# A change to a kernel

A Trainium2 kernel in raw Bass. Each change is traced through the code before it is run; then its result is given, and at the end why.

## The inputs

The reference program's inputs, by name, type and shape:

~~~text
x: float32 [2, 1024, 256]
ctx_1024: float32 [2, 77, 256]
L0_xattn_w_q: float32 [256, 256]
L0_xattn_w_k: float32 [256, 256]
L0_xattn_w_v: float32 [256, 256]
L0_xattn_w_o: float32 [256, 256]
L0_ffn_gate_w: float32 [8, 256]
L0_ffn_w1: float32 [8, 256, 256]
L0_ffn_w2: float32 [8, 256, 256]
L0_ffn_w3: float32 [8, 256, 256]
L0_ffn_sw1: float32 [256, 256]
L0_ffn_sw2: float32 [256, 256]
L0_ffn_sw3: float32 [256, 256]
L0_ffn_expert_bias: float32 [8]
~~~

## The kernel

This version passes the check below. Parts that the changes do not touch are left out, as marked.

~~~python
import numpy as np
import concourse.bass as bass
from concourse import mybir
F32 = mybir.dt.float32
F32R = mybir.dt.float32r
BF16 = mybir.dt.bfloat16
I32 = mybir.dt.int32
U32 = mybir.dt.uint32
ALU = mybir.AluOpType
ACT = mybir.ActivationFunctionType
AXX = mybir.AxisListType.X
P = 128
BATCH, SEQ, DIM = 2, 1024, 256
KEYS, HEADS = 77, 16
HD = DIM // HEADS
TOKENS = BATCH * SEQ
TILES = TOKENS // P
TILES_PER_BATCH = SEQ // P
KT = DIM // P
EXPERTS, TOPK = 8, 2
EPS = 1e-5
BANK = 512
HEADS_PER_BANK = 4
BANK_COLS = HEADS_PER_BANK * KEYS
HALF_COLS = HEADS * KEYS // 2
CHUNKS = -(-HEADS * KEYS // P)
WHOLE_CHUNKS, CHUNK_REST = divmod(HEADS * KEYS, P)
PCOLS = CHUNKS * P
VHEADS = 3
VN = CHUNKS * VHEADS
# ... lines 31 to 38 stand in the diff
EXPERT, SCORE, ID_EVEN, ID_ODD = DIM, DIM + 2, DIM + 4, DIM + 5
ROW = DIM + 6
ROW_BUFS = 8
LIST_BUFS = 4
RESULTS = TOPK * TOKENS
TILES_B = TOPK * TOKENS // P + EXPERTS - 1
PART = 512
PARTS = (EXPERTS + 1) * EW // PART
PART_ORDER = tuple(range(EXPERTS * EW // PART, PARTS)) + tuple(range(EXPERTS * EW // PART))
SHARED_PARTS = EW // PART
# ... lines 49 to 62 stand in the diff
    for g, (first, n) in enumerate(GROUPS):
        if first + n - 1 == t:
            return g
    return None
def placed_in(i):
    for g, (first, n) in enumerate(GROUPS):
# ... lines 69 to 71 left out
def group_of(t):
    return max(g for g, (first, _) in enumerate(GROUPS) if first <= t)
def shared_tile(n):
# ... lines 75 to 89 stand in the diff
    return t.rearrange("p (a b) -> p a b", a=a)
def layer_kernel(nc, x, xt, ctxt, wqt, wkt, wvt, wot, gatet, bias, wffn, out):
# ... lines 92 to 110 left out
    wq, attn, attn_t = attn_both[:, :], attn_both[:, 0:DIM], attn_both[:, DIM:2 * DIM]
    gate = sb("gate", KT * EXPERTS)
    bias_b = sb("bias_b", EXPERTS)
    w_stage = sb("w_stage", STAGES * PART)
    w_hi = sb("w_hi", (EXPERTS + 1) * EW, F32R)
    w_lo = sb("w_lo", (EXPERTS + 1) * EW, F32R)
    k_hi = sb("k_hi", BATCH * 2 * BANK_COLS, F32R)
    k_lo = sb("k_lo", BATCH * 2 * BANK_COLS, F32R)
    vals = sb("vals", BATCH * VN * HV)
    ident = sb("ident", P)
    mean_of = sb("mean_of", P)
# ... lines 122 to 125 left out
    silu_table = sb("silu_table", 1)
# ... lines 127 to 142 left out
    probs, probs_t = sb("probs", PCOLS), sb("probs_t", PCOLS)
# ... lines 144 to 148 left out
    mask_sum = sb("mask_sum", (len(GROUPS) + 1) * EXPERTS, BF16)
    dest = sb("dest", TILES * TOPK, I32)
    counts, counts_i = sb("counts", EXPERTS), sb("counts_i", EXPERTS, I32)
    over = sb("over", EXPERTS * TILES)
    n_tiles, end_tile = sb("n_tiles", EXPERTS), sb("end_tile", EXPERTS)
# ... lines 154 to 159 stand in the diff
    v_rows = v_rows0[:, :], act_s[:, 0:CHUNKS * HD]
    is_mine, shares = sb("is_mine", TOPK), sb("shares", TOPK)
    share, place = sb("share", TILES_B), sb("place", TILES_B, I32)
    list_rows = probs[:, 0:LIST_BUFS * ROW]
    y_rows = probs_t[:, 0:2 * DIM]
    passed = probs_t[:, 2 * DIM:2 * DIM + TILES_B * EXPERTS]
    passed_n = probs_t[:, 2 * DIM + TILES_B * EXPERTS:2 * DIM + 2 * TILES_B * EXPERTS]
    sum_tiles = w_hi[:, 0:TILES * TOPK * DIM].bitcast(F32).rearrange("p (t w) -> p t w", t=TILES)
# ... lines 168 to 174 stand in the diff
        "x0_in x1_in x2_in x3_in xt0_in xt1_in xt2_in xt3_in ctx_in wk_in wq_in wv_in wo_in gate_in bias_in "
        "w_in0 w_in1 w_in2 w_in3 split_hi split_lo "
        "filled masked pads_done k_ps k_high k_low k_masked head_rows v_ps v_out v_stored v_in0 v_in1 v_done "
        "mean_ps centred "
        "ln1_step rstd1_done q_ps q_high q_low s_ps maxed peak_ps peak_out shifted exped pt_ps pt_out "
# ... lines 180 to 188 stand in the diff
    links_of = [2 + 2 * n + 6 for _, n in GROUPS]
    links_before = [sum(links_of[:g]) for g in range(len(GROUPS))]
    with nc.Block() as block:
        @block.sync
        def _(sp):
# ... lines 194 to 202 left out
            sp.wait_ge(s["filled"], 17)
            for b in range(BATCH):
                to = v3(v_rows[b], CHUNKS)
# ... lines 206 to 212 left out
            for n, part in enumerate(PART_ORDER):
# ... lines 214 to 217 left out
                sp.dma_start(w_stage[:, cols(n % STAGES, PART)],
                             wffn[:, cols(part, PART)]).then_inc(w_in[n % STAGES], 16)
# ... lines 220 to 222 left out
            for e in range(EXPERTS):
                n_rows = sp.value_load(counts_i[0:1, e:e + 1], min_val=0, max_val=TOKENS)
                sp.dma_start(lists[bass.ds(n_rows + e * REGION, P), :], pad_rows[:, :]).then_inc(s["pad_out"], 16)
# ... lines 226 to 244 left out
                sp.dma_start(out_tiles[:, t:t + tiles, :], resid_tiles[:, t:t + tiles, :]).then_inc(s["c_out"], 16)
            sp.wait_ge(s["c_out"], 16 * len(SUM_GROUPS))
        @block.gpsimd
        def _(pool):
# ... lines 249 to 267 left out
            pool.tensor_tensor(head_mask[:, :], head_of[:, 0:HEADS_PER_BANK], head_of[:, HEADS_PER_BANK:],
                               ALU.add).then_inc(s["masked"], 1)
# ... lines 270 to 287 left out
            def norm_scale(t):
                pool.wait_ge(s["ln2_step"], 4 * (t + 1))
                pool.tensor_tensor(rstd2[:, t:t + 1], ve2[:, t:t + 1], minus_half[:, :],
                                   ALU.pow).then_inc(s["rstd2_done"], 1)
                pool.wait_ge(s["rstd2_done"], 2 * t + 1)
                pool.tensor_tensor(shift2[:, t:t + 1], minus_mean[:, t:t + 1], rstd2[:, t:t + 1],
                                   ALU.mult).then_inc(s["rstd2_done"], 1)
            def scatter(t):
                slot = t % ROW_BUFS
                pool.wait_ge(s["dest_done"], group_of(t) + 1)
                for k in range(TOPK):
                    n = t * TOPK + k
# ... lines 300 to 327 stand in the diff
            for j in range(TILES_B):
                par = j % 2
                pool.wait_ge(s["b_y"], j + 1)
# ... lines 331 to 336 stand in the diff
            act.dma_start(wq[:, :], wqt).then_inc(s["wq_in"], 16)
            act.dma_start(wv, wvt).then_inc(s["wv_in"], 16)
            act.dma_start(gate[:, :], gatet).then_inc(s["gate_in"], 16)
            act.dma_start(bias_b[:, :], bias.partition_broadcast(P)).then_inc(s["bias_in"], 16)
            def copied(to, source, ready, value, done):
                act.wait_ge(s[ready], value)
                act.activation(to, source, ACT.Copy).then_inc(s[done], 1)
# ... lines 344 to 348 left out
            def exponentials(i, g):
# ... lines 350 to 352 left out
                act.activation(v3(probs[:, cols(g, HALF_COLS)], 2),
                               v3(psum[:, 2 * g * BANK:2 * (g + 1) * BANK], 2)[:, :, 0:BANK_COLS],
# ... lines 355 to 361 stand in the diff
                    act.activation(w_hi[:, cols(PART_ORDER[n], PART)], w_stage[:, cols(n % STAGES, PART)],
                                   ACT.Copy).then_inc(s["split_hi"], 1)
            def tokens_t(t):
                copied(x2_t[:, cols(t)], r_b[:, 0:DIM], "t2_ps", t + 1, "t2_out")
            def logits(t):
                g = group_ending(t)
                if g is not None:
                    act.wait_ge(s["gate_ps"], t + 1)
                    n = GROUPS[g][1] * EXPERTS
                    act.activation(th[:, 0:n], r_b[:, LOGIT_COL:LOGIT_COL + n], ACT.Tanh,
                                   scale=0.5).then_inc(s["tanh_g"], 1)
            def normed_rows(t):
                slot = t % ROW_BUFS
                act.wait_ge(s["rstd2_done"], 2 * t + 2)
# ... lines 376 to 390 stand in the diff
                gates = hidden_b[n % 2][:, 0:DIM]
                if shared_tile(n) is not None:
                    act.activation(act_s[:, :], gates, ACT.Silu).then_inc(s["b_silu"], 1)
                else:
                    j = n - EARLY
                    act.wait_ge(s["b_meta"], j + 1)
# ... lines 397 to 406 stand in the diff
                    need(act, b_out[j % 2], (j - j % 2) * 8)
                    act.activation(y_rows[:, cols(j % 2)], y_b[:, 0:DIM], ACT.Copy,
                                   scale=share[:, j:j + 1]).then_inc(s["b_y"], 1)
            copied(q_hi[:, :], q_b[:, 0:DIM], "q_ps", 1, "q_high")
            copied(v_raw, o_b[0:KEYS, 0:BATCH * DIM], "v_ps", 1, "v_out")
            act.wait_ge(s["v_out"], 1)
# ... lines 413 to 451 stand in the diff
        @block.vector
        def _(dve):
            tt, stt, ts = dve.tensor_tensor, dve.scalar_tensor_tensor, dve.tensor_scalar
            def values(b):
                dve.wait_ge(s[f"v_in{b}"], 32)
                to = v3(vals[:, cols(b, VN * HV)], VN)
                source = v3(v_rows[b], CHUNKS)
# ... lines 459 to 461 left out
                dve.tensor_copy(to[:, :, HD:HV], val_mask[:, :].unsqueeze(2)).then_inc(s["v_done"], 1)
# ... lines 463 to 478 left out
            def stats_variance(t):
                dve.wait_ge(s["ln1_step"], 3 * t + 2)
                ts(ve1[:, t:t + 1], mv1[:, 2 * t + 1:2 * t + 2], EPS, None, ALU.add).then_inc(s["ln1_step"], 1)
            def residual(t):
                x1 = resid[:, cols(t)]
                dve.wait_ge(s["o_ps"], t + 1)
                tt(x1, x1, a_b[:, 0:DIM], ALU.add).then_inc(s["x1_done"], 1)
# ... lines 486 to 494 left out
            def divided(t):
                heads = v3(o_b[:, 0:HEADS * HV], HEADS)
                dve.wait_ge(s["pv_ps"], t + 1)
                dve.reciprocal(row_inv[:, :].unsqueeze(2), heads[:, :, HD:HV]).then_inc(s["inv_done"], 1)
                dve.wait_ge(s["inv_done"], t + 1)
                tt(v3(attn[:, :], HEADS), heads[:, :, 0:HD],
                   row_inv[:, :].unsqueeze(2).to_broadcast([P, HEADS, HD]), ALU.mult).then_inc(s["normed"], 1)
# ... lines 502 to 504 left out
            def route_choice(g):
                n, done, w = GROUPS[g][1], links_before[g], GROUPS[g][1] * EXPERTS
                step = s["route_step"]
                dve.wait_ge(s["tanh_g"], g + 1)
                if g == 0:
                    dve.wait_ge(s["bias_in"], 16)
                ts(score[:, 0:w], th[:, 0:w], 0.5, 0.5, ALU.mult, ALU.add).then_inc(step, 1)
                dve.wait_ge(step, done + 1)
                tt(v3(ranked[:, 0:w], n), v3(score[:, 0:w], n),
                   bias_b[:, :].unsqueeze(1).to_broadcast([P, n, EXPERTS]), ALU.add).then_inc(step, 1)
                dve.wait_ge(step, done + 2)
                for u in range(n):
                    dve.max(top8[:, cols(u, EXPERTS)], ranked[:, cols(u, EXPERTS)]).then_inc(step, 1)
                for u in range(n):
                    dve.wait_ge(step, done + 3 + u)
                    dve.max_index(top8_i[:, cols(u, EXPERTS)], top8[:, cols(u, EXPERTS)],
                                  ranked[:, cols(u, EXPERTS)]).then_inc(step, 1)
            def route_masks(g):
                first, n = GROUPS[g]
                slot, done, w = first % ROW_BUFS, links_before[g] + 2 + 2 * n, n * EXPERTS
# ... lines 525 to 535 left out
                dve.wait_ge(step, done + 2)
# ... lines 537 to 539 left out
                tt(v3(mask[:, first * EXPERTS:first * EXPERTS + w], n), hot[:, :, 0, :], hot[:, :, 1, :],
                   ALU.add).then_inc(step, 1)
                dve.wait_ge(step, done + 4)
                dve.tensor_reduce(meta[:, :, SCORE:SCORE + TOPK],
                                  picked[:, 0:2 * w].rearrange("p (t k e) -> p t k e", t=n, k=TOPK),
                                  axis=AXX, op=ALU.add).then_inc(step, 1)
                with nc.allow_low_precision(reason="counts of at most sixteen are exact in bf16"):
                    dve.tensor_reduce(mask_sum[:, cols(g + 1, EXPERTS)],
                                      mask[:, 0:first * EXPERTS + w].rearrange("p (t e) -> p e t", e=EXPERTS),
                                      axis=AXX, op=ALU.add).then_inc(step, 1)
            def ranks_picked(g):
                first, n = GROUPS[g]
                w = n * EXPERTS
                hot = onehot[:, 0:2 * w].rearrange("p (t k e) -> p t k e", t=n, k=TOPK)
                to = picked_r[:, 0:2 * w].rearrange("p (t k e) -> p t k e", t=n, k=TOPK)
                dve.wait_ge(s["rank_ps"], g + 1)
                tt(to, hot, v3(a_b[:, RANK_COL:RANK_COL + w], n).unsqueeze(2)
                   .to_broadcast([P, n, TOPK, EXPERTS]), ALU.mult).then_inc(s["rank_read"], 1)
            def placed(g):
                first, n = GROUPS[g]
                slot, w = first % ROW_BUFS, n * EXPERTS
                meta = rows[:, slot * ROW:(slot + n) * ROW].rearrange("p (t c) -> p t c", t=n)
                to = picked_r[:, 0:2 * w].rearrange("p (t k e) -> p t k e", t=n, k=TOPK)
                dve.tensor_copy(meta[:, :, EXPERT:EXPERT + TOPK], v3(chosen[:, 0:n * TOPK], n)).then_inc(s["place_step"], 1)
                dve.wait_ge(s["rank_read"], g + 1)
                dve.tensor_reduce(v3(ranks2[:, 0:n * TOPK], n), to, axis=AXX, op=ALU.add).then_inc(s["place_step"], 1)
                dve.tensor_copy(meta[:, :, ID_EVEN:ID_ODD + 1],
                                ids[:, first:first + n].unsqueeze(2).to_broadcast([P, n, 2])).then_inc(s["place_step"], 1)
                dve.wait_ge(s["place_step"], 4 * g + 3)
                stt(dest_f[:, 0:n * TOPK], chosen[:, 0:n * TOPK], float(REGION), ranks2[:, 0:n * TOPK],
                    ALU.mult, ALU.add).then_inc(s["place_step"], 1)
# ... lines 571 to 576 stand in the diff
            dve.wait_ge(s["head_rows"], 1)
            ts(v3(of_head[:, :], HEADS_PER_BANK), head_row[:, :].unsqueeze(2)
               .to_broadcast([P, HEADS_PER_BANK, KEYS]), -1.0, None, ALU.mult).then_inc(s["head_rows"], 1)
            dve.wait_ge(s["k_high"], 1)
            stt(k_raw_lo, r_b[:, 0:2 * BATCH * KEYS], float(HD) ** -0.5, k_raw_hi.bitcast(F32),
                ALU.mult, ALU.subtract).then_inc(s["k_low"], 1)
            dve.wait_ge(s["mean_ps"], 1)
            tt(v3(wq_c[:, :], KT), v3(wq[:, :], KT), a_b[:, 0:DIM].unsqueeze(1).to_broadcast([P, KT, DIM]),
               ALU.subtract).then_inc(s["centred"], 1)
# ... lines 586 to 592 left out
            for i in range(TILES):
# ... lines 594 to 597 left out
                dve.wait_ge(s["s_ps"], i + 1)
                if i == 0:
                    dve.wait_ge(s["filled"], 17)
# ... lines 601 to 618 left out
                if placing is not None:
                    placed(placing)
                g = group_ending(i - 4)
                if g is not None and GROUPS[g][1] == 4:
                    route_masks(g)
                g = group_ending(i - 3)
                if g is not None:
# ... lines 626 to 637 stand in the diff
                dve.wait_ge(s["b_silu"], n + 1)
                need(dve, s["b_ht_ps"], n - 1)
                to, up = hid[:, cols(par)], hidden_b[par][:, DIM:2 * DIM]
                if shared_tile(n) is not None:
                    tt(to, act_s[:, :], up, ALU.mult).then_inc(s["b_hid"], 1)
                else:
                    j = n - EARLY
                    stt(to, up, share[:, j:j + 1], act_s[:, :], ALU.mult, ALU.mult).then_inc(s["b_hid"], 1)
            def h_low(n):
                dve.wait_ge(s["b_h_high"], n + 1)
                tt(h_lo[:, :], ht_b[:, 0:DIM], h_hi[:, :].bitcast(F32), ALU.subtract).then_inc(s["b_h_low"], 1)
            def shared_added(n):
                dve.wait_ge(s["b_y_ps"], n + 1)
                acc = resid[:, cols(shared_tile(n))]
                tt(acc, acc, y_b[:, 0:DIM], ALU.add).then_inc(s["b_added"], 1)
# ... lines 653 to 658 left out
            def my_share(j):
# ... lines 660 to 664 left out
                tt(place[:, j:j + 1], list_rows[:, a:a + 1], is_mine[:, 1:2], ALU.add).then_inc(s["b_share"], 1)
                dve.wait_ge(s["b_share"], 2 * (j + 1))
                tt(share[:, j:j + 1], shares[:, 0:1], shares[:, 1:2], ALU.add).then_inc(s["b_meta"], 1)
            def step_b(n):
                h_low(n)
                m = n + 3
# ... lines 671 to 711 stand in the diff
            dve.tensor_copy(counts_i[:, :], r_b[:, COUNT_COL:COUNT_COL + EXPERTS]).then_inc(s["counted"], 1)
            dve.tensor_copy(counts[:, :], r_b[:, COUNT_COL:COUNT_COL + EXPERTS]).then_inc(table, 1)
            ranks_picked(last)
            placed(last)
# ... lines 716 to 720 left out
            dve.tensor_reduce(n_tiles[:, :], v3(over[:, :], EXPERTS), axis=AXX, op=ALU.add).then_inc(table, 1)
            dve.wait_ge(table, 3)
            dve.tensor_tensor_scan(end_tile[:, :], ones_e[:, :], n_tiles[:, :], 0.0,
                                   ALU.mult, ALU.add).then_inc(table, 1)
            dve.wait_ge(table, 4)
            tt(v3(passed, TILES_B), iota_j[:, :].unsqueeze(2).to_broadcast([P, TILES_B, EXPERTS]),
               end_tile[:, :].unsqueeze(1).to_broadcast([P, TILES_B, EXPERTS]), ALU.is_ge).then_inc(table, 1)
            step_b(4)
            dve.wait_ge(table, 5)
            dve.tensor_reduce(expert_f[:, :], v3(passed, TILES_B), axis=AXX, op=ALU.add).then_inc(table, 1)
            tt(v3(passed_n, TILES_B), v3(passed, TILES_B),
               n_tiles[:, :].unsqueeze(1).to_broadcast([P, TILES_B, EXPERTS]), ALU.mult).then_inc(table, 1)
            dve.wait_ge(table, 7)
            dve.tensor_reduce(before_f[:, :], v3(passed_n, TILES_B), axis=AXX, op=ALU.add).then_inc(table, 1)
            dve.wait_ge(table, 8)
            tt(row_f[:, :], iota_j[:, :], before_f[:, :], ALU.subtract).then_inc(table, 1)
# ... lines 737 to 739 left out
            stt(row_f[:, :], row_f[:, :], float(P), before_f[:, :], ALU.mult, ALU.add).then_inc(table, 1)
            dve.wait_ge(table, 11)
            ts(row_i[:, :], row_f[:, :], float(EXPERTS * REGION), None, ALU.min).then_inc(table, 1)
            ts(column_i[:, :], expert_f[:, :], float(EXPERTS - 1), float(EW), ALU.min, ALU.mult).then_inc(table, 1)
# ... lines 744 to 759 stand in the diff
            mm = pe.matmul
            def product(to, stationary, moving, start=True, stop=True, group=True):
                (ah, al), (bh, bl) = stationary, moving
                mm(to, ah, bl, start=start, stop=False, skip_group_check=not group)
                mm(to, al, bh, start=False, stop=False, skip_group_check=not group)
                return mm(to, ah, bh, start=False, stop=stop and group, skip_group_check=not group)
            def transposed(to, source):
                for kt in range(KT):
                    last = pe.transpose(to[:, cols(kt, P)], source[:, cols(kt, P)], ident[:, :])
                return last
            def values():
                pe.wait_ge(s["wv_in"], 16)
                for b in range(BATCH):
                    for kt in range(KT):
                        last = mm(o_b[0:KEYS, cols(b)], ctx_t[:, cols(kt * BATCH + b, KEYS)], wv[:, cols(kt)],
                                  start=kt == 0, stop=kt == KT - 1)
                last.then_inc(s["v_ps"], 1)
            def queries(t):
# ... lines 778 to 781 left out
                for half in range(2):
                    for kt in range(KT):
                        last = mm(q_b[:, cols(half, P)], wq_c[:, kt * DIM + half * P:kt * DIM + (half + 1) * P],
                                  x_t[:, t * DIM + kt * P:t * DIM + (kt + 1) * P], start=kt == 0, stop=kt == KT - 1)
                last.then_inc(s["q_ps"], 1)
# ... lines 787 to 796 stand in the diff
                        k = [v[band, cols(batch * 2 + half, BANK_COLS)] for v in (k_hi, k_lo)]
                        last = product(bank[2 * r + half][:, 0:BANK_COLS], q, k, group=False)
                last.then_inc(s["s_ps"], 1)
            def peaks(t):
                pe.wait_ge(s["maxed"], t + 1)
                pe.transpose(a_b[:, PEAK_COL:PEAK_COL + P], row_max[:, :], ident[:, :]).then_inc(s["peak_ps"], 1)
            def shifted(t):
# ... lines 804 to 806 left out
                for g in range(4):
                    tile = slice(32 * g, 32 * (g + 1))
                    last = mm(bank[g][:, 0:BANK_COLS], peak_t[tile, :], of_head[tile, :], start=False, stop=True,
                              skip_group_check=True)
# ... lines 811 to 817 stand in the diff
                batch = t // TILES_PER_BATCH
                if t % TILES_PER_BATCH == 0:
                    pe.wait_ge(s["v_done"], (VHEADS + 1) * (batch + 1))
                for c in range(lo, hi):
                    if c % 4 == 0:
                        pe.wait_ge(s["pt_out"], 3 * t + c // 4 + 1)
                    last = mm(o_b[:, head_base(c) * HV:(head_base(c) + VHEADS) * HV],
                              probs_t[:, cols(c, P)], vals[:, cols(batch * CHUNKS + c, VHEADS * HV)],
                              start=c == 0, stop=c == CHUNKS - 1, skip_group_check=True)
                if hi == CHUNKS:
                    last.then_inc(s["pv_ps"], 1)
            def attn_transposed(t):
                pe.wait_ge(s["normed"], t + 1)
                need(pe, s["x1_done"], t)
                transposed(a_b, attn).then_inc(s["at_ps"], 1)
            def projected(t):
                if t == 0:
                    pe.wait_ge(s["wo_in"], 16)
                pe.wait_ge(s["at_out"], t + 1)
                for kt in range(KT):
                    last = mm(a_b[:, 0:DIM], attn_t[:, cols(kt, P)], wo[:, cols(kt)],
                              start=kt == 0, stop=kt == KT - 1)
                last.then_inc(s["o_ps"], 1)
            def normed_transposed(t):
                pe.wait_ge(s["xn2_done"], t + 1)
                g = group_of(t)
                if GROUPS[g][0] == t:
                    need(pe, s["tanh_g"], g)
                slot = t % ROW_BUFS
                transposed(r_b, rows[:, slot * ROW:slot * ROW + DIM]).then_inc(s["t2_ps"], 1)
            def gates(t):
                if t == 0:
                    pe.wait_ge(s["gate_in"], 16)
                pe.wait_ge(s["t2_out"], t + 1)
                a = LOGIT_COL + (t - GROUPS[group_of(t)][0]) * EXPERTS
                for kt in range(KT):
                    last = mm(r_b[:, a:a + EXPERTS], x2_t[:, t * DIM + kt * P:t * DIM + (kt + 1) * P],
                              gate[:, cols(kt, EXPERTS)], start=kt == 0, stop=kt == KT - 1)
                last.then_inc(s["gate_ps"], 1)
            def ranks(g):
                first, n = GROUPS[g]
                pe.wait_ge(s["x1_done"], PROJECTED[g])
                need(pe, s["peak_out"], min(first + n + (5 if n == 4 else 4), TILES))
                w = n * EXPERTS
                pe.wait_ge(s["route_step"], links_before[g] + links_of[g])
                mm(a_b[:, RANK_COL:RANK_COL + w], upper[:, :], mask[:, first * EXPERTS:first * EXPERTS + w],
                   start=True, stop=False)
                if g:
                    mm(v3(a_b[:, RANK_COL:RANK_COL + w], n), ones[:, :],
                       mask_sum[:, cols(g, EXPERTS)].unsqueeze(1).to_broadcast([P, n, EXPERTS]),
                       start=False, stop=False)
                for u in range(n - 1):
                    left = n - 1 - u
                    last = mm(v3(a_b[:, RANK_COL + (u + 1) * EXPERTS:RANK_COL + w], left), ones[:, :],
                              mask[:, cols(first + u, EXPERTS)].unsqueeze(1).to_broadcast([P, left, EXPERTS]),
                              start=False, stop=u == n - 2)
                last.then_inc(s["rank_ps"], 1)
# ... lines 875 to 880 stand in the diff
                for kt in range(KT):
                    last = mm(r_b[:, cols(half, BATCH * KEYS)],
                              wk[:, kt * DIM + half * P:kt * DIM + (half + 1) * P],
# ... lines 884 to 890 stand in the diff
            pe.wait_ge(s["centred"], 1)
            queries(0)
            values()
            for i in range(TILES):
# ... lines 895 to 900 stand in the diff
                peaks(i)
                if live(i - 1):
                    attended(i - 1, VALUE_SPLIT, CHUNKS)
                shifted(i)
                g = placed_in(i)
                if g is not None:
# ... lines 907 to 926 stand in the diff
                if shared_tile(n) is not None:
                    return EXPERTS * EW
# ... lines 929 to 938 stand in the diff
            ahead = [EXPERTS * EW]
            def hidden_transposed(n):
                pe.wait_ge(s["b_hid"], n + 1)
                transposed(ht_b, hid[:, cols(n % 2)]).then_inc(s["b_ht_ps"], 1)
            def down(n, column):
                pe.wait_ge(s["b_h_low"], n + 1)
                for kt in range(KT):
                    last = product(y_b[:, 0:DIM], [v[:, cols(kt, P)] for v in (h_hi, h_lo)],
                                   [v[:, bass.ds(column + KT * UP + kt * DIM, DIM)] for v in (w_hi, w_lo)],
                                   start=kt == 0, stop=kt == KT - 1)
                last.then_inc(s["b_y_ps"], 1)
            def step_b(n):
                hidden_transposed(n)
                if n + 3 < ITEMS and shared_tile(n + 3) is None:
                    if n + 3 == EARLY:
                        pe.wait_ge(s["split_lo"], PARTS * (PART // PIECE))
                        pe.wait_ge(s["table_step"], TABLE_LINKS)
                    rows_transposed(n + 3 - EARLY)
                if n + 2 < ITEMS:
                    gate_up(n + 2, ahead[0])
                column = first_column(n)
                if n + 3 < ITEMS:
                    ahead[0] = first_column(n + 3)
# ... lines 962 to 983 stand in the diff
            counted()
            down(2, shared)
            for n in range(3, ITEMS):
# ... lines 987 to 991 left out
def kernel(**inputs):
# ... lines 993 to 1002 left out
    shared = expert(a["ffn_sw1"], a["ffn_sw3"], a["ffn_sw2"])
# ... lines 1004 to 1022 left out
~~~

## The check

Each version is built for the chip and then run in the instruction-level simulator with its race detector on. The run must end, and the outputs must be finite and agree with the reference within bounds. A version can fail by a data race, a semaphore race, a deadlock, NaN or inf, wrong values, a read of memory that it has not written, or a refusal by the build. The simulator fills memory that was never written with NaN and refuses most reads of bytes that still belong to an earlier tile.

## Change 1, to the kernel above

~~~diff
--- before.py
+++ after.py
@@ -31,8 +31,11 @@
 VW = VHEADS * HD
 HV = HD + 1
 VALUE_SPLIT = 8
-SPLIT_FROM, SPLIT_PARTS = 2, 3
-SCATTERS = {9: (0,), 10: (1,), 11: (2, 3), 13: (4, 5), 14: (6, 7, 8), 15: (9,)}
+SPLIT_FROM, SPLIT_PARTS = 2, (3, 3, 3, 3, 3, 3, 3, 2, 2, 2)
+SCATTERS = {9: (0,), 10: (1,), 11: (2,), 12: (3,), 13: (4, 5), 14: (6, 7), 15: (8, 9)}
+SHARED_SPLIT = {13: (0, 1), 15: (2, 3)}
+SPLIT_BESIDE = {2: 6, 3: 7, 4: 8, 13: 9, 17: 10, 21: 11, 25: 12, 48: 13, 49: 14, 50: 15}
+HOME = (2, 3, 0, 1, 4, 5, 2, 3, 4, 5, 2, 3, 4, 5, 2, 3)
 UP = 2 * DIM
 EW = KT * UP + KT * DIM
 REGION = TOKENS + P
@@ -49,14 +52,17 @@
 STAGES = 4
 PIECE = 256
 GROUPS = ((0, 4), (4, 4), (8, 2), (10, 2), (12, 2), (14, 2))
-PROJECTED = (7, 11, 12, 14, 15, 16)
+PROJECTED = (7, 11, 12, 14, 16, 16)
 EARLY = 9
 ITEMS = TILES + TILES_B
 LAST_EXPERT = EARLY + TILES_B - 1
+POOL_SUMS = 4
 SUM_GROUPS = ((0, 2), (2, 2), (4, 2), (6, 2), (8, 1), (9, 2), (11, 2), (13, 2), (15, 1))
 LOGIT_COL, COUNT_COL = DIM, DIM + 32
 RANK_COL, PEAK_COL = DIM, DIM + P
 TABLE_LINKS = 13
+WARM_UP = 7
+TURNED_BANK = (0, 2, 3)
 def head_base(c):
     return min(P * c // KEYS, HEADS - VHEADS)
 def group_ending(t):
@@ -75,15 +81,20 @@
     if n < EARLY:
         return n
     return n - TILES_B if n > LAST_EXPERT else None
-def shared_before(n):
-    return min(n, EARLY) + max(n - LAST_EXPERT - 1, 0)
+def item_of(t):
+    return t if t < EARLY else t + TILES_B
+def split_beside(n):
+    return SPLIT_BESIDE.get(n)
 def need(eng, semaphore, value):
     if value > 0:
         eng.wait_ge(semaphore, value)
 def live(t):
     return 0 <= t < TILES
 def parts_at(i):
-    return [n for n in range(PARTS) if n // SPLIT_PARTS + SPLIT_FROM == i]
+    if not 0 <= i - SPLIT_FROM < len(SPLIT_PARTS):
+        return []
+    done = sum(SPLIT_PARTS[:i - SPLIT_FROM])
+    return list(range(done, done + SPLIT_PARTS[i - SPLIT_FROM]))
 def cols(n, width=DIM):
     return bass.ds(n * width, width)
 def v3(t, a):
@@ -154,6 +165,10 @@
     expert_f, before_f, row_f = (sb(n, TILES_B) for n in ("expert_f", "before_f", "row_f"))
     column_i, row_i = sb("column_i", TILES_B, I32), sb("row_i", TILES_B, I32)
     x2_hi, x2_lo = sb("x2_hi", 2 * DIM, F32R), sb("x2_lo", 2 * DIM, F32R)
+    homes = [[v[:, a:a + DIM] for v in pair] for pair, a in (
+        ((x2_hi, x2_lo), 0), ((x2_hi, x2_lo), DIM), ((k_hi, k_lo), 0), ((k_hi, k_lo), DIM),
+        ((k_hi, k_lo), 2 * BANK_COLS), ((k_hi, k_lo), 2 * BANK_COLS + DIM))]
+    shared_hi, shared_lo = ([homes[home][half] for home in HOME] for half in range(2))
     act_s, hid = sb("act_s", DIM), sb("hid", 2 * DIM)
     h_hi, h_lo = sb("h_hi", DIM, F32R), sb("h_lo", DIM, F32R)
     v_raw = hid[0:KEYS, 0:BATCH * DIM]
@@ -168,7 +183,7 @@
     psum = nc.alloc_psum_tensor("psum", [P, 8 * BANK], F32)
     bank = [psum[:, n * BANK:(n + 1) * BANK] for n in range(8)]
     o_b, q_b, a_b, r_b = bank[4:8]
-    hidden_b, ht_b, y_b = (bank[3], bank[0]), bank[1], bank[2]
+    hidden_b, ht_b, y_b = (bank[1], bank[0]), bank[3], bank[2]
     score_view = (psum[:, 0:4 * BANK].rearrange("p (g c) -> p g c", g=4)[:, :, 0:BANK_COLS]
                   .rearrange("p g (h k) -> p g h k", k=KEYS))
     s = {name: nc.alloc_semaphore(name) for name in (
@@ -180,9 +195,9 @@
         "pv_ps inv_done normed at_ps at_out o_ps x1_done ln2_step rstd2_done xn2_done "
         "t2_ps t2_out gate_ps tanh_g route_step rank_ps rank_read place_step dest_done "
         "scat0 scat1 scat2 scat3 scat4 scat5 scat6 scat7 counts_ps counted table_step pad_out "
-        "b_in0 b_in1 b_in2 b_in3 b_t_ps b_x_high b_x_low b_h_ps b_silu b_hid b_ht_ps b_h_high b_h_low b_y_ps "
+        "x2_high x2_low b_in0 b_in1 b_in2 b_in3 b_t_ps b_x_high b_x_low b_h_ps b_silu b_hid b_ht_ps b_h_high b_h_low b_y_ps "
         "b_added b_y b_mine b_share b_meta b_out0 b_out1 "
-        "c_in0 c_in1 c_in2 c_in3 c_in4 c_in5 c_in6 c_in7 c_in8 c_first c_sum c_out").split()}
+        "c_in0 c_in1 c_in2 c_in3 c_in4 c_in5 c_in6 c_in7 c_in8 c_pool c_first c_sum c_out").split()}
     w_in, scat = [s[f"w_in{n}"] for n in range(STAGES)], [s[f"scat{n}"] for n in range(ROW_BUFS)]
     b_in, b_out = [s[f"b_in{n}"] for n in range(LIST_BUFS)], [s["b_out0"], s["b_out1"]]
     c_in = [s[f"c_in{n}"] for n in range(len(SUM_GROUPS))]
@@ -300,28 +315,31 @@
                     pool.indirect_dma_start(
                         lists, bass.IndirectOffsetOnAxis(ap=dest[:, n:n + 1], axis=0),
                         rows[:, cols(slot, ROW)], None).then_inc(scat[slot], 16)
-            def low_parts(i):
-                for n in parts_at(i):
-                    pool.wait_ge(s["split_hi"], n + 1)
-                    for piece in range(PART // PIECE):
-                        to = bass.ds(PART_ORDER[n] * PART + piece * PIECE, PIECE)
-                        of = bass.ds((n % STAGES) * PART + piece * PIECE, PIECE)
-                        pool.tensor_tensor(w_lo[:, to], w_stage[:, of], w_hi[:, to].bitcast(F32),
-                                           ALU.subtract).then_inc(s["split_lo"], 1)
+            def low_part(n):
+                pool.wait_ge(s["split_hi"], n + 1)
+                for piece in range(PART // PIECE):
+                    to = bass.ds(PART_ORDER[n] * PART + piece * PIECE, PIECE)
+                    of = bass.ds((n % STAGES) * PART + piece * PIECE, PIECE)
+                    pool.tensor_tensor(w_lo[:, to], w_stage[:, of], w_hi[:, to].bitcast(F32),
+                                       ALU.subtract).then_inc(s["split_lo"], 1)
             query_scale(0)
             for i in range(TILES):
                 if live(i - 2):
                     norm_scale(i - 2)
+                parts = parts_at(i)
+                for n in parts[:2]:
+                    low_part(n)
                 if live(i + 1):
                     query_scale(i + 1)
+                for n in parts[2:]:
+                    low_part(n)
                 for t in SCATTERS.get(i, ()):
                     scatter(t)
-                low_parts(i)
             norm_scale(TILES - 2)
             scatter(10)
             scatter(11)
+            norm_scale(TILES - 1)
             scatter(12)
-            norm_scale(TILES - 1)
             scatter(13)
             scatter(14)
             scatter(15)
@@ -331,6 +349,13 @@
                 pool.indirect_dma_start(
                     results, bass.IndirectOffsetOnAxis(ap=place[:, j:j + 1], axis=0),
                     y_rows[:, cols(par)], None).then_inc(b_out[par], 16)
+            for g in range(POOL_SUMS):
+                t, tiles = SUM_GROUPS[g]
+                rows_b = sum_tiles[:, t:t + tiles, :]
+                pool.wait_ge(c_in[g], 16)
+                for u in range(tiles):
+                    pool.tensor_tensor(x2_t[:, cols(t + u)], rows_b[:, u, 0:DIM], rows_b[:, u, DIM:],
+                                       ALU.add).then_inc(s["c_pool"], 1)
         @block.scalar
         def _(act):
             act.dma_start(ctx_t, ctxt).then_inc(s["ctx_in"], 16)
@@ -355,7 +380,7 @@
                                ACT.Exp, scale=rstd1[:, i:i + 1]).then_inc(s["exped"], 1)
             def probs_out(i, g):
                 n = min(BANK, PCOLS - BANK * g)
-                copied(probs_t[:, BANK * g:BANK * g + n], bank[g][:, 0:n], "pt_ps", 3 * i + g + 1, "pt_out")
+                copied(probs_t[:, BANK * g:BANK * g + n], bank[TURNED_BANK[g]][:, 0:n], "pt_ps", 3 * i + g + 1, "pt_out")
             def high_parts(i):
                 for n in parts_at(i):
                     act.wait_ge(w_in[n % STAGES], 16 * (n // STAGES + 1))
@@ -376,15 +401,17 @@
                 need(act, scat[slot], 16 * TOPK * (t // ROW_BUFS))
                 act.activation(rows[:, slot * ROW:slot * ROW + DIM], resid[:, cols(t)], ACT.Identity,
                                scale=rstd2[:, t:t + 1], bias=shift2[:, t:t + 1]).then_inc(s["xn2_done"], 1)
-            def x_high(n):
-                par, t = n % 2, shared_tile(n)
-                if t is not None:
-                    need(act, s["b_h_ps"], n - 1)
-                    source = x2_t[:, cols(t)]
-                else:
-                    act.wait_ge(s["b_t_ps"], n - EARLY + 1)
-                    source = q_b[:, 0:DIM]
-                act.activation(x2_hi[:, cols(par)], source, ACT.Copy).then_inc(s["b_x_high"], 1)
+            def shared_high(t):
+                act.wait_ge(s["t2_out"], t + 1)
+                before = [u for u in range(t) if HOME[u] == HOME[t]]
+                if before:
+                    act.wait_ge(s["b_h_ps"], item_of(before[-1]) + 1)
+                elif HOME[t] >= 2:
+                    act.wait_ge(s["s_ps"], TILES_PER_BATCH * (HOME[t] // 2))
+                act.activation(shared_hi[t], x2_t[:, cols(t)], ACT.Copy).then_inc(s["x2_high"], 1)
+            def x_high(j):
+                act.wait_ge(s["b_t_ps"], j + 1)
+                act.activation(x2_hi[:, cols(j % 2)], q_b[:, 0:DIM], ACT.Copy).then_inc(s["b_x_high"], 1)
             def silu(n):
                 act.wait_ge(s["b_h_ps"], n + 1)
                 need(act, s["b_hid"], n)
@@ -397,10 +424,13 @@
                     act.activation(act_s[:, :], gates, ACT.Silu, scale=share[:, j:j + 1]).then_inc(s["b_silu"], 1)
             def step_b(n):
                 copied(h_hi[:, :], ht_b[:, 0:DIM], "b_ht_ps", n + 1, "b_h_high")
-                if n + 3 < ITEMS:
-                    x_high(n + 3)
+                if n + 3 < ITEMS and shared_tile(n + 3) is None:
+                    x_high(n + 3 - EARLY)
                 if n + 2 < ITEMS:
                     silu(n + 2)
+                beside = split_beside(n)
+                if beside is not None:
+                    shared_high(beside)
                 if shared_tile(n) is None:
                     j = n - EARLY
                     act.wait_ge(s["b_y_ps"], n + 1)
@@ -413,39 +443,41 @@
             act.dma_start(value_rows.rearrange("b (h k) d -> k b h d", k=KEYS),
                           v_raw.rearrange("k (b h d) -> k b h d", b=BATCH, d=HD)).then_inc(s["v_stored"], 16)
             for i in range(TILES):
+                if live(i - 3):
+                    tokens_t(i - 3)
                 high_parts(i)
+                for t in SHARED_SPLIT.get(i, ()):
+                    shared_high(t)
+                if live(i - 3):
+                    logits(i - 3)
                 peaks(i)
+                if live(i - 2):
+                    normed_rows(i - 2)
                 exponentials(i, 0)
                 exponentials(i, 1)
                 if live(i + 1):
                     copied(q_hi[:, :], q_b[:, 0:DIM], "q_ps", i + 2, "q_high")
-                if i == TILES - 1:
-                    x_high(0)
-                    x_high(1)
-                if live(i - 2):
-                    normed_rows(i - 2)
-                probs_out(i, 0)
                 if live(i - 1):
                     copied(attn_t[:, :], a_b[:, 0:DIM], "at_ps", i, "at_out")
+                probs_out(i, 0)
                 probs_out(i, 1)
                 probs_out(i, 2)
-                if live(i - 2):
-                    tokens_t(i - 2)
-                    logits(i - 2)
+            tokens_t(TILES - 3)
+            act.activation(silu_table[:, :], silu_table[:, :], ACT.Silu)
+            shared_high(4)
+            shared_high(5)
+            normed_rows(TILES - 2)
+            logits(TILES - 3)
             silu(0)
-            normed_rows(TILES - 2)
-            x_high(2)
-            silu(1)
             copied(attn_t[:, :], a_b[:, 0:DIM], "at_ps", TILES, "at_out")
             tokens_t(TILES - 2)
+            silu(1)
             copied(h_hi[:, :], ht_b[:, 0:DIM], "b_ht_ps", 1, "b_h_high")
-            x_high(3)
+            normed_rows(TILES - 1)
             silu(2)
-            normed_rows(TILES - 1)
+            tokens_t(TILES - 1)
+            logits(TILES - 1)
             copied(h_hi[:, :], ht_b[:, 0:DIM], "b_ht_ps", 2, "b_h_high")
-            tokens_t(TILES - 1)
-            x_high(4)
-            logits(TILES - 1)
             silu(3)
             for n in range(2, ITEMS):
                 step_b(n)
@@ -571,6 +603,10 @@
                 dve.wait_ge(s["place_step"], 4 * g + 4)
                 dve.tensor_copy(dest[:, first * TOPK:(first + n) * TOPK],
                                 dest_f[:, 0:n * TOPK]).then_inc(s["dest_done"], 1)
+            def shared_low(t):
+                dve.wait_ge(s["x2_high"], t + 1)
+                tt(shared_lo[t], x2_t[:, cols(t)], shared_hi[t].bitcast(F32),
+                   ALU.subtract).then_inc(s["x2_low"], 1)
             dve.wait_ge(s["masked"], 1)
             dve.tensor_reduce(head_row[:, :], ident[:, :].rearrange("p (g j) -> p j g", g=4)[:, 0:HEADS_PER_BANK, :],
                               axis=AXX, op=ALU.add).then_inc(s["head_rows"], 1)
@@ -626,12 +662,12 @@
                     route_choice(g)
                     if GROUPS[g][1] == 2:
                         route_masks(g)
-            def x_low(n):
-                par = n % 2
-                dve.wait_ge(s["b_x_high"], n + 1)
-                t = shared_tile(n)
-                source = q_b[:, 0:DIM] if t is None else x2_t[:, cols(t)]
-                tt(x2_lo[:, cols(par)], source, x2_hi[:, cols(par)].bitcast(F32),
+                for t in SHARED_SPLIT.get(i, ()):
+                    shared_low(t)
+            def x_low(j):
+                par = j % 2
+                dve.wait_ge(s["b_x_high"], j + 1)
+                tt(x2_lo[:, cols(par)], q_b[:, 0:DIM], x2_hi[:, cols(par)].bitcast(F32),
                    ALU.subtract).then_inc(s["b_x_low"], 1)
             def hidden(n):
                 par = n % 2
@@ -671,41 +707,40 @@
                 expert = m < ITEMS and shared_tile(m) is None
                 if expert:
                     mine(m - EARLY)
-                if m < ITEMS:
-                    x_low(m)
                 if expert:
+                    x_low(m - EARLY)
                     my_share(m - EARLY)
                 if n + 2 < ITEMS:
                     hidden(n + 2)
+                beside = split_beside(n)
+                if beside is not None:
+                    shared_low(beside)
                 if shared_tile(n) is not None:
                     shared_added(n)
             before_last, last = len(GROUPS) - 2, len(GROUPS) - 1
-            x_low(0)
-            x_low(1)
             residual(TILES - 2)
             residual_mean(TILES - 2)
             residual_variance(TILES - 2)
+            divided(TILES - 1)
+            shared_low(4)
+            shared_low(5)
+            hidden(0)
             route_choice(before_last)
-            hidden(0)
-            route_masks(before_last)
-            ranks_picked(before_last)
-            divided(TILES - 1)
-            x_low(2)
-            placed(before_last)
-            hidden(1)
-            h_low(0)
             residual(TILES - 1)
             residual_mean(TILES - 1)
             residual_variance(TILES - 1)
-            x_low(3)
+            route_masks(before_last)
+            h_low(0)
+            hidden(1)
+            ranks_picked(before_last)
+            placed(before_last)
             hidden(2)
             shared_added(0)
+            route_choice(last)
             h_low(1)
-            x_low(4)
+            route_masks(last)
             shared_added(1)
             hidden(3)
-            route_choice(last)
-            route_masks(last)
             step_b(2)
             table = s["table_step"]
             dve.wait_ge(s["counts_ps"], 1)
@@ -744,16 +779,21 @@
             def summed(g):
                 t, tiles = SUM_GROUPS[g]
                 acc, rows_b = v3(resid[:, :], TILES)[:, t:t + tiles, :], sum_tiles[:, t:t + tiles, :]
+                if g < POOL_SUMS:
+                    dve.wait_ge(s["c_pool"], t + tiles)
+                    dve.wait_ge(s["b_added"], t + tiles)
+                    tt(acc, acc, v3(x2_t[:, :], TILES)[:, t:t + tiles, :], ALU.add).then_inc(s["c_sum"], 1)
+                    return
                 dve.wait_ge(c_in[g], 16)
                 dve.wait_ge(s["b_added"], t + tiles)
                 tt(acc, acc, rows_b[:, :, 0:DIM], ALU.add).then_inc(s["c_first"], 1)
-                dve.wait_ge(s["c_first"], g + 1)
+                dve.wait_ge(s["c_first"], g - POOL_SUMS + 1)
                 tt(acc, acc, rows_b[:, :, DIM:], ALU.add).then_inc(s["c_sum"], 1)
             for n in range(5, ITEMS):
                 step_b(n)
-                if n >= ITEMS - 4:
-                    summed(n - (ITEMS - 4))
-            for g in range(4, len(SUM_GROUPS)):
+                if n >= ITEMS - 2:
+                    summed(n - (ITEMS - 2))
+            for g in range(2, len(SUM_GROUPS)):
                 summed(g)
         @block.tensor
         def _(pe):
@@ -787,10 +827,10 @@
             def scores(t):
                 batch = t // TILES_PER_BATCH
                 pe.wait_ge(s["q_low"], t + 1)
-                need(pe, s["pt_out"], 3 * t)
                 if t % TILES_PER_BATCH == 0:
                     pe.wait_ge(s["k_masked"], 4 * (batch + 1))
                 for half in range(2):
+                    need(pe, s["pt_out"], 3 * t + half - 1)
                     for r in range(2):
                         band = slice(64 * r, 64 * r + 64)
                         q = [v[band, cols(half, P)] for v in (q_hi, q_lo)]
@@ -811,7 +851,7 @@
                 last.then_inc(s["shifted"], 1)
             def probs_transposed(t, lo, hi):
                 for c in range(lo, hi):
-                    last = pe.transpose(bank[c // 4][:, cols(c % 4, P)], probs[:, cols(c, P)], ident[:, :])
+                    last = pe.transpose(bank[TURNED_BANK[c // 4]][:, cols(c % 4, P)], probs[:, cols(c, P)], ident[:, :])
                     if c % 4 == 3 or c == CHUNKS - 1:
                         last.then_inc(s["pt_ps"], 1)
             def attended(t, lo=0, hi=CHUNKS):
@@ -875,6 +915,9 @@
             def counted():
                 mm(r_b[:, COUNT_COL:COUNT_COL + EXPERTS], ones[:, :],
                    mask_sum[:, cols(len(GROUPS), EXPERTS)]).then_inc(s["counts_ps"], 1)
+            pe.wait_ge(s["filled"], 3)
+            for _ in range(WARM_UP):
+                mm(bank[0][:, 0:P], mean_of[:, :], mean_of[:, :])
             pe.wait_ge(s["ctx_in"], 16)
             pe.wait_ge(s["wk_in"], 16)
             for half in range(2):
@@ -884,7 +927,6 @@
                               ctx_t[:, cols(kt, BATCH * KEYS)], start=kt == 0, stop=kt == KT - 1)
             last.then_inc(s["k_ps"], 1)
             pe.wait_ge(s["wq_in"], 16)
-            pe.wait_ge(s["filled"], 3)
             for kt in range(KT):
                 last = mm(a_b[:, 0:DIM], mean_of[:, :], wq[:, cols(kt)], start=kt == 0, stop=kt == KT - 1)
             last.then_inc(s["mean_ps"], 1)
@@ -895,6 +937,8 @@
                 scores(i)
                 if live(i - 1):
                     attended(i - 1, 0, VALUE_SPLIT)
+                if live(i - 3):
+                    gates(i - 3)
                 if i == 0:
                     pe.wait_ge(s["masked"], 1)
                     pe.wait_ge(s["filled"], 17)
@@ -907,20 +951,18 @@
                     ranks(g)
                 if live(i + 1):
                     queries(i + 1)
+                if live(i - 2):
+                    normed_transposed(i - 2)
                 pe.wait_ge(s["exped"], 2 * i + 1)
                 probs_transposed(i, 0, 4)
                 if live(i - 1):
                     attn_transposed(i - 1)
                 pe.wait_ge(s["exped"], 2 * i + 2)
                 probs_transposed(i, 4, CHUNKS)
-                if live(i - 2):
-                    normed_transposed(i - 2)
                 if live(i - 1):
                     projected(i - 1)
-                if live(i - 2):
-                    gates(i - 2)
             def rows_transposed(j):
-                pe.wait_ge(s["b_x_low"], EARLY + j)
+                need(pe, s["b_x_low"], j)
                 pe.wait_ge(b_in[j % LIST_BUFS], 16 * (j // LIST_BUFS + 1))
                 transposed(q_b, list_rows[:, cols(j % LIST_BUFS, ROW)]).then_inc(s["b_t_ps"], 1)
             def first_column(n):
@@ -929,10 +971,15 @@
                 j = n - EARLY
                 return pe.value_load(column_i[0:1, j:j + 1], min_val=0, max_val=(EXPERTS - 1) * EW)
             def gate_up(n, column):
-                par = n % 2
-                pe.wait_ge(s["b_x_low"], n + 1)
+                t = shared_tile(n)
+                if t is None:
+                    pe.wait_ge(s["b_x_low"], n - EARLY + 1)
+                    x = [v[:, cols((n - EARLY) % 2)] for v in (x2_hi, x2_lo)]
+                else:
+                    pe.wait_ge(s["x2_low"], t + 1)
+                    x = shared_hi[t], shared_lo[t]
                 for kt in range(KT):
-                    last = product(hidden_b[par], [v[:, cols(par * KT + kt, P)] for v in (x2_hi, x2_lo)],
+                    last = product(hidden_b[n % 2], [v[:, cols(kt, P)] for v in x],
                                    [v[:, bass.ds(column + kt * UP, UP)] for v in (w_hi, w_lo)],
                                    start=kt == 0, stop=kt == KT - 1)
                 last.then_inc(s["b_h_ps"], 1)
@@ -962,22 +1009,23 @@
                 down(n, column)
             shared = EXPERTS * EW
             pe.wait_ge(s["split_lo"], SHARED_PARTS * (PART // PIECE))
+            attended(TILES - 1)
+            gates(TILES - 3)
             gate_up(0, shared)
-            attended(TILES - 1)
-            ranks(len(GROUPS) - 2)
-            gate_up(1, shared)
             attn_transposed(TILES - 1)
             normed_transposed(TILES - 2)
-            hidden_transposed(0)
             projected(TILES - 1)
             gates(TILES - 2)
+            gate_up(1, shared)
+            hidden_transposed(0)
             gate_up(2, shared)
+            normed_transposed(TILES - 1)
+            ranks(len(GROUPS) - 2)
             down(0, shared)
+            gates(TILES - 1)
             hidden_transposed(1)
-            normed_transposed(TILES - 1)
+            gate_up(3, shared)
             down(1, shared)
-            gates(TILES - 1)
-            gate_up(3, shared)
             hidden_transposed(2)
             gate_up(4, shared)
             ranks(len(GROUPS) - 1)
~~~

### Trace

1. Diff in order.
- Constants: `SPLIT_PARTS` becomes a tuple; new `SCATTERS`, `SHARED_SPLIT`, `SPLIT_BESIDE`, `HOME`, `PROJECTED[4]`=16, `POOL_SUMS`, `WARM_UP`, `TURNED_BANK`.
- `homes`: shared-tile operands live in `x2_hi/x2_lo` and `k_hi/k_lo`.
- PSUM: `hidden_b`=(1,0), `ht_b`=3, `y_b`=2.
- Semaphores `x2_high`, `x2_low`, `c_pool` are new.
- Pool: `low_part` moves, scatters are reordered, and sums go into `x2_t`.
- ACT, DVE and PE: orders change, `x_high/x_low` count experts only, `gates` run at i-3, `scores` waits per half, and a warm-up is added.

2. Does every weight part still get split? EW = 2·512+2·256 = 1536, so PARTS = 9·1536/512 = 27. The tuple sums to 7·3+3·2 = 27: i=2 gives 0..2, i=8 gives 18..20, i=11 gives 25,26. ACT and Pool both use `parts_at`. Stage n%4 is reused from part n-4. Part 5 at i=3 needs part 1 (i=2), and 26 at i=11 needs 22 (i=9). No part depends on a later iteration.

3. Can Pool lows before `query_scale(i+1)` block ACT? ACT's `high_parts(i)` precedes `exponentials(i, ...)` and follows only `tokens_t(i-3)`, whose `t2_ps` i-2 comes from PE iteration i-1. Nothing there needs `query_scale(i+1)`.

4. Turned banks. The ten chunks go to bank 0 (0-3), 2 (4-7) and 3 (8-9). `probs_out` uses the same map. Scores half 0 writes banks 0 and 2 after `pt_out` 3t-1; the bank 0 copy makes 3t-2 and the bank 2 copy 3t-1. Half 1 writes 1 and 3 after 3t. Is bank 1 free? Its last reader is `exponentials(t-1,0)`, and PE waited for that one's `exped` count before the transposes. Chunks 0-3 overwrite bank 0 after `exped` 2i+1, the rest after 2i+2. The scheme holds for t=0, 8 and 15.

5. After the loop `attended(15)` waits `pt_out` 46, 47, 48 before `gate_up(0)` (bank 1), `gate_up(1)` (bank 0), `hidden_transposed(0)` (bank 3) and `down(0)` (bank 2), so the copies are finished. `gate_up(2)` reuses bank 1 after `hidden_transposed(0)` waits `b_hid` 1; `gate_up(3)` follows `hidden_transposed(1)`, and `gate_up(4)` follows `hidden_transposed(2)`. `down(1)` reuses `y_b`: it waits `b_h_low` 2, and DVE issues `h_low(1)` after `shared_added(0)`. The Trainium skill calls the VectorE queue strict FIFO. `ht_b` is reused only after `down` waited for the previous `b_h_low`.

6. Homes. `k_hi` has 1232 columns; homes 2,3 lie in 0..511 (batch 0 is 0..615) and 4,5 in 616..1127. Tiles 0,1 wait `s_ps` 8 and tiles 4,5 wait 16. All scores readers of that batch are then finished. Does reuse collide?
- Tile 6 (home 2) waits `b_h_ps` 1; tile 10 waits 7; tile 12 waits 9.
- Tile 13 waits item 48, count 49; tile 14 waits 50; tile 15 waits 51.
- `gate_up(48)` is issued at PE step 46, 49 at 47 and 50 at 48, while ACT asks at steps 48, 49, 50.
- Tile 13 is item 52, multiplied at PE step 50; its low half comes from DVE step 48.
The low write follows `x2_high`, hence the same protection.

7. Homes 0,1 against experts. Tiles 2,3 use `x2_hi` slots 0,1. `x_high(0)` waits `b_t_ps` 1, from `rows_transposed(0)` at PE step 6, after `gate_up(2)` and `gate_up(3)`; the Trainium skill states that matmuls complete in program order. For j=2, `rows_transposed(2)` at step 8 follows `gate_up(9)` (j=0) at step 7. `q_b` reuse waits `need(..., j)`. For j=0 that is no wait, but the last `q_b` readers, for tile 15, finished before `scores(15)` passed `q_low` 16.

8. Gates one iteration later. PE i: `gates(i-3)` waits `t2_out` i-2, made first in ACT iteration i. `logits(i-3)` follows before `peaks(i)`; DVE's `route_choice(group_ending(i-3))` ends iteration i. Group 3 ends at 11: tanh at i=14, masks at i=14, ranks needing `peak_out` 16 at i=15. `normed_transposed(i-2)` overwrites `r_b` after `t2_out` and, at a group start, `tanh_g`. `th` is rewritten for group 3 at ACT i=14, after its reader at DVE i=12.

9. Does moving `normed_rows(i-2)` before the exponentials deadlock? It waits `rstd2_done`, from Pool's first call, from DVE's `ln2_step`. The DVE body's placement of the residual calls is in left-out lines. If they followed a wait on `q_high` i+2, a cycle would arise; the printed lines show none. It also waits scatter t-8: t=8 at i=10 needs scatter 0 at 9; t=11 at 13 needs 3 at 12; t=13 at 15 needs 5 at 13; t=14 and 15 need 6 and 7 at 14. All precede.

10. Tail deadlock check.
- ACT: `tokens_t(13)`, highs 4,5, `normed_rows(14)`, `logits(13)`, `silu(0)`, attn copy.
- PE: `attended(15)`, `gates(13)`, `gate_up(0)`, `attn_transposed(15)`; DVE's `divided(15)` comes before `hidden(0)`. `projected(15)` gets `at_out` 16. DVE's `residual(15)` then precedes `route_masks(4)`, and `ranks(4)` waits `x1_done` 16, which matches the new PROJECTED.
- `normed_transposed(15)` needs Pool's `norm_scale(15)`, now ahead of `scatter(12)`, whose `dest_done` 5 needs `ranks(4)` after that transpose. The move closes this cycle.
- DVE's `route_choice(5)` needs `gates(15)` after `down(0)`, fed by `h_low(0)` earlier. `hidden_transposed(1)` has `b_hid` 2. No cycle.

11. Pool sums. Four groups of two tiles write `x2_t` tiles 0..7 and `c_pool` reaches 2,4,6,8, matching `t + tiles`. The readers of those tiles (shared highs and lows to 7, gates) finish well before the last `b_y`, which Pool has waited on. All operands are SBUF. `c_first` waits g-3, first 1, correct. DVE calls g=0,1 at items 53,54, then 2..8.

12. Warm-up reads `mean_of` after `filled` 3, the same guard as before, and writes bank 0, which scores restart. The silu-table activation touches a one-column scratch; its fill and any earlier use are in left-out lines. SP's list-load waits are left out too, so a dependence on the old `b_x_low` counts cannot be checked.

13. Forecast: the riskiest new access is `shared_high` writing into `k_hi`, closed by the `s_ps` 8 and 16 waits and the `b_h_ps` reuse waits. The remaining doubt is a deadlock through unprinted DVE or SP lines. A pass is expected.

Verdict before the run: it passes the check (chance of passing: 78 in 100).

### Result

The version passed the check. It also gave the right result on a Trainium2 chip.

## Why change 1 passed

A near version deadlocked:

~~~text
DeadlockException: Deadlock detected!
simulate(): machine quiescent with 55 timeline(s) still parked — deadlock:
  core 0 I-1216: parked on SemWait { wait: SyncWait { sync_type: semaphore, id: 157, ant_name: Some("ln2_step"), wait_mode: sem_ge_imm, wait_value: Some(64), wait_reg: None }, receive_overhead_ns: 35 }
  core 0 I-122: parked on SemWait { wait: SyncWait { sync_type: semaphore, id: 178, ant_name: Some("counted"), wait_mode: sem_ge_imm, wait_value: Some(1), wait_reg: None }, receive_overhead_ns: 0 }
[cut]
~~~

From that version to this one:

~~~diff
--- before.py
+++ after.py
@@ -468,7 +468,7 @@
             shared_high(5)
             normed_rows(TILES - 2)
+            logits(TILES - 3)
             silu(0)
             copied(attn_t[:, :], a_b[:, 0:DIM], "at_ps", TILES, "at_out")
-            logits(TILES - 3)
             tokens_t(TILES - 2)
             silu(1)
@@ -1011,8 +1011,8 @@
             pe.wait_ge(s["split_lo"], SHARED_PARTS * (PART // PIECE))
             attended(TILES - 1)
+            gates(TILES - 3)
             gate_up(0, shared)
             attn_transposed(TILES - 1)
             normed_transposed(TILES - 2)
-            gates(TILES - 3)
             projected(TILES - 1)
             gates(TILES - 2)
~~~

The place that could most easily break is the first tile of the last group. On PE, `normed_transposed(TILES - 2)` is tile 14, where `GROUPS[5]` starts, so `need(pe, s["tanh_g"], g)` waits for 5.

The fifth `tanh_g` increment comes from ACT's `logits(13)`, which first waits `gate_ps` 14. That count comes from PE's `gates(TILES - 3)`. The passing version issues `gates(TILES - 3)` before the transpose. Its own wait, `t2_out` 14, is met by `tokens_t(TILES - 3)`, first in ACT's tail.

The near version placed these gates after `normed_transposed(TILES - 2)`. PE then waited for `tanh_g` 5 ahead of the instruction that leads to it. DVE's `route_choice(before_last)` needs the same 5 and stands before `residual(TILES - 1)`. `ln2_step` therefore never reaches 64, the value for which Pool's `norm_scale(TILES - 1)` waits: the first printed line. `counted` 1, never reached, is also downstream. The printed part of the message does not name the PE and ACT pair; the code gives that cycle.

The deciding rule is from the code: an in-order stream must issue the producer of a count before waiting on something derived from it. Within the loop, `gates(i - 3)` precedes `normed_transposed(i - 2)`.

The trace in hindsight. The forecast was right.

Step 10, the tail walk, decided it, and its `norm_scale(15)` before `scatter(12)` argument holds. It listed `gates(13)` ahead of the transposes but never tested `tanh_g` 5 against `normed_transposed(14)`, the wait that the near version fell over. Step 8 had named the `tanh_g` wait at a group start without carrying it to tile 14.

Step 9's doubt about the DVE residual calls and step 12's about SP's waits and the silu scratch rested on left-out lines. The simulator pass shows no deadlock from them there, and the chip run gave the right result.

To carry over. When gates and transposes are reordered in the unrolled tail of a software pipeline, take the first tile of each group and check that the instructions leading to the `tanh_g` count it waits for are issued earlier on the same engine.
